# A change to a kernel

A Trainium2 kernel in raw Bass. Each change is traced through the code before it is run; then its result is given, and at the end why.

## The inputs

From the reference program:

~~~python
kernel_name = 'mk_lm_tower_d2_tok_ids256_r4_7c9a2e'
~~~

The reference program's inputs, by name, type and shape:

~~~text
x: int32 [64, 256]
L0_tok_emb_table: float32 [256, 64]
L0_tok_W1: float32 [64, 128]
L0_tok_b1: float32 [64]
L0_tok_W2: float32 [64, 64]
L0_tok_b2: float32 [64]
L0_tok_gamma: float32 [64]
L0_tok_beta: float32 [64]
L0_attn_x_mix: float32 [6, 64]
L0_attn_W_r: float32 [64, 64]
L0_attn_W_k: float32 [64, 64]
L0_attn_W_v: float32 [64, 64]
L0_attn_W_o: float32 [64, 64]
L0_attn_A_w: float32 [64, 64]
L0_attn_B_w: float32 [64, 64]
L0_attn_b_w: float32 [64]
L0_attn_A_a: float32 [64, 64]
L0_attn_B_a: float32 [64, 64]
L0_attn_b_a: float32 [64]
L0_attn_A_g: float32 [64, 128]
L0_attn_B_g: float32 [128, 64]
L0_attn_k_k: float32 [64]
L0_attn_k_a: float32 [64]
L0_attn_r_k: float32 [64]
L0_attn_gn_w: float32 [64]
L0_attn_gn_b: float32 [64]
L0_ffn_gamma: float32 [64]
L0_ffn_beta: float32 [64]
L0_ffn_Wr: float32 [64, 8]
L0_ffn_br: float32 [8]
L0_ffn_W1: float32 [8, 64, 128]
L0_ffn_b1: float32 [8, 128]
L0_ffn_W2: float32 [8, 128, 64]
L0_ffn_b2: float32 [8, 64]
L1_attn_qkv_w: float32 [64, 192]
L1_attn_qkv_b: float32 [192]
L1_attn_proj_w: float32 [64, 64]
L1_attn_proj_b: float32 [64]
L1_ffn_W_gat: float32 [64, 16]
L1_ffn_att_src: float32 [4, 4]
L1_ffn_att_dst: float32 [4, 4]
L1_ffn_b_gat: float32 [16]
L1_ffn_ln_gamma: float32 [16]
L1_ffn_ln_beta: float32 [16]
L1_ffn_W1: float32 [4, 64, 128]
L1_ffn_b1: float32 [4, 128]
L1_ffn_W2: float32 [4, 128, 64]
L1_ffn_b2: float32 [4, 64]
L1_ffn_edge_index: int32 [2, 262144]
~~~

## The kernel

This version passes the check below. Parts that the changes do not touch are left out, as marked.

~~~python
from contextlib import ExitStack
import numpy as np
import concourse.bass as bass
from concourse import mybir
ALU=mybir.AluOpType; ACT=mybir.ActivationFunctionType; AX=mybir.AxisListType
F32=mybir.dt.float32; I32=mybir.dt.int32; U32=mybir.dt.uint32; BF16=mybir.dt.bfloat16
P=128; D=64; M=16384; NT=M//P; EPS=1e-5
HALVES=[(0,slice(0,D)),(1,slice(D,P))]
GI=16
AI=32
T=256; C=64; NC=T//C; LANES=2; ITERS=64//2//LANES
DECAY=-0.6065306597126334
PE_STEPS="xg h0 proj glin vtok zz ss BKt At gtk bon G1 G2 L p2 x2 p4 x4 p8 x8 EE MKV E2 Z0 Z1 W W1T Sp0 O0 U1 Sp1 O1 U2 Sp2 O2 U3 O3 yT wo".split()
ACT_STEPS="h0s xs V th za sgt tw ta sq e1 e2 e3 lnk rn BKs Ats gts bons p2s p4s p8s EEs MKVs E2s Z0s W1Ts S1 S2 S3 Os osq lnv rstd yTs".split()
DVE_STEPS="oneh sg w cs cm a kq ssm kn A R b0 B t1 kp K rk g1 g2 l o d1 d2 d4 d8 Z1 W U1 U2 U3 mu oc var on gw gb bv ob og h".split()
COLS="b_w b_a k_k k_a r_k mr mw mk mv ma mg b_w2 b_a2 nk_a".split()
A_STEPS=dict(pe="xT qkv sc PT pv oT pj".split(), act="xs xTs q ex PTs oTs".split(), dve="kb vb mx sb sm rc on h".split())
G_STEPS=dict(pe="xT hg".split(), act="xs xTs hgs".split(), dve="ms rs md rd".split())
Y_STEPS=dict(pe=["h0","h1","y0","h2","y1","h3","y2","y3"], act=[f"g{e}" for e in range(4)], dve=["b0","b1"])
NE=262144; EC=NE//P
RC=EC
CW=64; NCH=RC//CW; NB=3; FPC=2
OOB=float(1<<20)
BIG=1e30
ROW=24
KBIAS=0x20000000
LOC=11; XL=7
class Lane:
    def __init__(self,banks,pe,act,dve,first):
        self.ps=banks; self.pe=pe; self.act=act; self.dve=dve; self.first=first
def merge_at(j,half):
    start=sum(14+i for i in range(1,j))
    return (start+1+(half*(1+j)))%2
def network():
    steps=[("x",1<<b,1<<lv if lv<LOC else 0) for lv in range(1,LOC+1) for b in range(lv-1,-1,-1)]
    for j in range(1,XL+1):
        steps+=[("sign",j,0),("move",2*j-1,0)]+[("x",16<<b,0) for b in range(j-1,-1,-1)]
        steps+=[("move",2*j,0)]+[("x",1<<b,0) for b in range(LOC-1,-1,-1)]
    return steps
def prog(nc, x, embT_d, w1T_d, tb1_d, w2T_d, rows_d, proj_d, wv_d, ag_d, lora_d, bg_d, wo_d, cols_d,
         gam_d, wr_d, br_d, w1_d, b1_d, w2_d, b2_d, qkv_d, proj1_d, wg_d, att_d, lw1_d, lb1_d, lw2_d, lb2_d, fin_d, edges, out):
    with ExitStack() as ctx:
        sb=lambda n,s,d=F32: ctx.enter_context(nc.sbuf_tensor(n,s,d))
        pt=lambda n,s,d=F32: ctx.enter_context(nc.psum_tensor(n,s,d))
        sem=lambda n: ctx.enter_context(nc.semaphore(n))
# ... lines 46 to 52 stand in the diff
        def bump(off,end):
            at=[off]
            def take(shape,dt=F32):
                n=int(np.prod(shape)); n=n if dt!=BF16 else (n+1)//2
                v=arena[:,at[0]:at[0]+n]; at[0]+=n
                assert at[0]<=end,(at[0],end)
                if dt!=F32: v=v.bitcast(dt)
                if len(shape)==2: v=v.rearrange("p (a b) -> p a b",b=shape[1])
                if len(shape)==3: v=v.rearrange("p (a b c) -> p a b c",b=shape[1],c=shape[2])
                return v
            take.at=at
            return take
        PS=[pt(f"bank{k}",[P,512]) for k in range(8)]
        zero_b=sb("zero_b",[P,P],BF16); rowp_f=sb("rowp_f",[P,1]); rowp_i=sb("rowp_i",[P,1],I32); rowbase=sb("rowbase",[P,1])
        sgn_i=sb("sign_bits",[P,8],I32); sgn=sb("signs",[P,8]); sgm=sb("sign_changes",[P,8])
        thr=sb("node_thresholds",[P,NT],I32); frow=sb("row_firsts_all",[P,P]); piv=sb("pivots",[P,RC//64]); prevk=sb("previous_row_last",[P,1])
        r1=sb("search_a",[P,NT]); r2=sb("search_b",[P,NT]); r3=sb("search_c",[P,NT]); idx1=sb("pivot_row_idx",[P,NT],I32); idx2=sb("key_block_idx",[P,NT],I32)
        endp=sb("end_pos",[P,NT]); startp=sb("start_pos",[P,NT]); none_=sb("no_edges",[P,NT]); sidx=sb("start_idx",[P,NT],I32); eidx=sb("end_idx",[P,NT],I32)
        zrow=sb("zero_word",[1,1]); rowk=sb("row_flags",[P,8]); rowi=sb("row_ints",[P,8],I32); fidx=sb("first_end_idx",[P,1],I32); didx=sb("first_dst_idx",[P,1],I32)
        sorting=bump(S0,TOTAL); K=[sorting([RC]),sorting([RC])]
        late=bump(A0,C0); gidx=late([RC],I32); cont=late([RC]); neg=late([RC]); nodeG=late([NT,ROW]); esf=late([NT,4])
        rowx=late([3,20]); crow=late([2,20]); fixr=late([ROW]); fixw=late([2,4]); dst0=late([ROW]); cT=late([5,P]); cM=late([P+1]); cS=late([P+1]); zfill=bump(11400,C0)([512])
        land2=bump(D0,TOTAL)([NT,32]); land3=bump(A0,C0)([NT,64]); same=bump(3*RC,C0)([RC])
        strm=bump(C0,D0); adx=strm([RC,4]); rch=strm([NB*CW,ROW]).rearrange("p (s c) f -> p s c f",s=NB)
        ee=strm([CW,4]); mm_=strm([CW+1,4]); xe=strm([2*CW,4]).rearrange("p (k c) f -> p k c f",k=2); carry=strm([2,ROW])
        s_ld=sem("edges_loaded"); s_const=sem("constants_ready"); s_v=sem("dve_step"); s_key=sem("keys_ready")
        s_sd=sem("sort_block_ready"); s_st=sem("sort_block_stored"); s_sl=sem("sort_block_loaded")
        s_ks=sem("keys_stored"); s_fr=sem("row_firsts_loaded"); s_i2=sem("search_indices_ready"); s_l2=sem("pivots_gathered"); s_l3=sem("blocks_gathered")
        s_eps=sem("end_positions_ready"); s_ep=sem("end_positions_stored"); s_epl=sem("start_positions_loaded"); s_zf=sem("zeros_for_terms_ready"); s_zs=sem("terms_zeroed")
        s_gi=sem("gather_indices_ready"); s_ads=sem("dst_terms_scattered"); s_adl=sem("dst_terms_loaded"); s_d0=sem("first_dst_gathered")
        s_gat=[sem(f"gathered_{k}") for k in range(NB)]; s_sum=sem("sums_ready"); s_sst=[sem(f"sums_stored_{k}") for k in range(NB)]
        s_xa=sem("exp_arguments_ready"); s_xd=sem("exp_done"); s_ct=sem("carry_ready"); s_cp=sem("carry_transposed"); s_ca=sem("carry_exp_arguments"); s_ce=sem("carry_exp_done")
        s_fg=sem("first_ends_gathered"); s_fw2=sem("first_ends_ready"); s_fs=sem("first_ends_scattered"); s_eg=[sem(f"ends_gathered_{g}") for g in range(NT//32)]
        s_na=sem("node_exp_arguments"); s_ne=sem("node_exp_done")
        front=bump(A0,S0)
# ... lines 88 to 94 left out
        embT=front([256])[0:D]; w1T=front([D])[0:D]; w2T=front([D])[0:D]; tb1=front([1])[0:D]; hT=front([256])[0:D]
# ... lines 96 to 99 left out
        s_tv=sem("table_variance")
        early=bump(front.at[0],S0); dst_i=early([EC],I32); src_i=early([EC],I32)
        L=[]
        for l in range(LANES):
            B=Lane(PS[4*l:4*l+4],sem(f"pe_step_{l}"),sem(f"act_step_{l}"),sem(f"dve_step_{l}"),1); L.append(B)
            B.ld=sem(f"tokens_loaded_{l}"); B.tk=front([512],I32)
# ... lines 106 to 111 left out
            B.dta=front([4,D]); B.dtb=front([4,D]); B.EE=front([2,4,D]); B.E2=front([4,D]); B.Z0=front([4,2,D])
            B.Z1=front([4,2,D]); B.Wy=front([4,2,D]); B.W1T=front([4,D]); B.U=front([4,D]); B.S=front([4,D])
            B.O=front([4,D]); B.oc=front([4,D]); B.osq=front([4,D]); B.st=front([4,4]); B.yT=front([T])
            B.sq=B.osq.rearrange("p c d -> p (c d)"); B.rn=B.yT; B.cm=B.O.rearrange("p c d -> p (c d)")
        s_w=sem("weights_loaded"); s_c=sem("masks_ready"); s_cb=sem("masks_copied"); s_prep=sem("weights_ready");
        s_t=sem("table_matmul"); s_ta=sem("table_act"); s_tt=sem("table_ready"); s_out=sem("out_stored"); s_z=sem("zeros_ready"); s_g=sem("pool_chain")
        col=lambda n: cols[:,COLS.index(n):COLS.index(n)+1]
        STEPS=dict(pe=PE_STEPS,act=ACT_STEPS,dve=DVE_STEPS)
        def mk(eng,me):
            def wait(l,i,*names):
                for e,st,sm in (("pe",PE_STEPS,L[l].pe),("act",ACT_STEPS,L[l].act),("dve",DVE_STEPS,L[l].dve)):
                    at=[st.index(nm.split(":")[1]) for nm in names if nm.split(":")[0]==e]
                    if at: eng.wait_ge(sm,i*len(st)+max(at)+(2 if e=="dve" else 1))
                if me=="pe": nc.tensor.ldweights(zero_b[:,:],tile_position=(0,0))
            return wait
        def c4(t): return t.rearrange("p (c t) -> p c t",c=4)
        halves=HALVES
        s_mc=sem("layer_masks_ready")
        con=bump(D0+4400,S0)
        fgam=con([2]); fwr=con([8]); fbr=con([8]); fw1=con([8,P]); fb1=con([8]); fw2=con([8,D]); fb2=con([D]); i2=con([D])
        con2=bump(D0+5130,S0)
        aw=con2([3*D]); ap=con2([D]); hmask=con2([8]); vmask=con2([2])
        gw=con2([16]); gatt=con2([2,16]); lw1=con2([4,P]); lb1=con2([4]); lw2=con2([4,D]); lb2=con2([4,D])
        iot=sb("iota8",[P,8]); iot_i=sb("iota8_i",[P,8],I32); mk_i=sb("mask_iota",[P,2],I32); mkf=sb("mask_iota_f",[P,2])
        eps=sb("eps",[P,1])
        xn=bump(C0,D0)([NT,D])
        sq=bump(C0+8192,D0)([NT,D])
        lst=sb("ln_stat",[P,4,NT])
# ... lines 140 to 146 stand in the diff
        wfa=take([NT+4,8]); gT=take([8,512])
        FL=[]
# ... lines 149 to 158 stand in the diff
            B.PT=take([4,P]); B.mx=take([8]); B.rs=take([8]); B.o=take([D]); B.oT=take([P])
        GL=lanes("gat",2,4,first=1); take=bump(C0+8192,D0)
        for B in GL:
            B.xs=take([4,D]); B.xT=take([512]); B.tm=take([4,16])
        YL=lanes("ffn1",2,4,first=1); take=bump(D0,D0+5130)
        for B in YL:
            B.xT=take([512]); B.hT=take([2,512]); B.ys=take([2,512])
        s_xst=[sem("xT_stored_0"),sem("xT_stored_1")]; s_tst=[sem("table_stored_0"),sem("table_stored_1")]
        s_xld=[sem("xT_loaded_0"),sem("xT_loaded_1")]; s_yst=[[sem(f"y{q}_stored_{l}") for l in range(2)] for q in range(2)]
        s_fw=sem("layer0_weights_loaded"); s_w2=sem("layer1_weights_loaded"); s_one=sem("ones_rows_ready")
        def need(eng,B,steps,i,*names,gate=False):
            for e,sm in (("pe",B.pe),("act",B.act),("dve",B.dve)):
                at=[steps[e].index(nm.split(":")[1]) for nm in names if nm.split(":")[0]==e]
                if at: eng.wait_ge(sm,i*len(steps[e])+max(at)+1+(B.first if e=="dve" else 0))
        def ended(eng,L,steps,iters):
            for B in L:
                for e,sm in (("pe",B.pe),("act",B.act),("dve",B.dve)):
                    eng.wait_ge(sm,iters*len(steps[e])+(B.first if e=="dve" else 0))
        def four(t): return t.rearrange("p (a b) -> p a b",a=4)
        fin=sb("final_rows",[P,3,16])
        GT=32; NG=NT//GT
        fa_=bump(C0,C0+8192)
        FS=[]
        for k in range(2):
            F=Lane(None,None,None,None,0); FS.append(F)
            F.agg=fa_([GT,16]); F.asq=fa_([GT,16]); F.sc8=fa_([GT,8]); F.m8=fa_([GT,8]); F.mi8=fa_([GT,8],U32); F.mf2=fa_([GT,2]); F.dd=fa_([GT]); F.w12=fa_([GT,2])
            F.q4=fa_([2*GT,4]).rearrange("p (k n) e -> p k n e",k=2); F.wf4=fa_([GT,4]); F.st=fa_([4,GT]); F.nx=fa_([2*GT,4]).rearrange("p (k n) e -> p k n e",k=2); F.den=fa_([GT,4])
        yt=fa_([8,4*D])
        ends=bump(C0+8192+NB*CW*ROW+2048,D0)([NT,ROW])
        fy=bump(S0,TOTAL); yb=[fy([8,4*D]),fy([8,4*D])]
        s_th=sem("gate_difference_ready"); s_tw=sem("gate_tanh_ready"); s_yl=[sem("y_loaded_0"),sem("y_loaded_1")]; s_yu=sem("y_used"); s_fn=sem("tokens_ready"); s_fv=sem("final_variance"); s_fl=sem("final_log"); s_fr2=sem("final_rstd")
        s_fin=sem("final_rows_loaded"); s_ya=sem("y_added")
# ... lines 191 to 193 left out
        sums3=sums_d.rearrange("(p c) f -> p c f",p=P)
        x4=xTd.rearrange("(n p) t -> p n t",p=D); y4=yd.rearrange("(n p) (q f) -> p n q f",p=P,q=2)
        @block.sync
        def _(sp):
            sp.dma_start(dst_i, edges[1].rearrange("(p c) -> p c",p=P)).then_inc(s_ld,16)
            sp.dma_start(src_i, edges[0].rearrange("(p c) -> p c",p=P)).then_inc(s_ld,16)
            sp.dma_start(fin[:,:,:],fin_d).then_inc(s_fin,16)
            sp.wait_ge(s_z,1)
            for q,(d,s) in enumerate([(embT[:,:],embT_d),(w1T[:,:],w1T_d),(w2T[:,:],w2T_d),(tb1[:,:],tb1_d),(rows[:,:,:],rows_d),
                      (raw[0:D,:,0:D],proj_d),(raw[D:P,:,D:P],proj_d),(lora[0:D,:,0:D],lora_d),(lora[D:P,:,D:P],lora_d),
                      (vraw[:,:],wv_d),(graw[0:D,0,:],ag_d),(graw[D:P,1,:],ag_d),(bg[:,:],bg_d),(wo[0:D,0,:],wo_d),(wo[D:P,1,:],wo_d),(cols[:,0:11],cols_d)]):
                sp.dma_start(d,s).then_inc(s_w,16)
            for j in range(1,XL+1):
                for half in range(2):
                    k=merge_at(j,half); n=2*(j-1)+half+1
                    sp.wait_ge(s_sd,n)
                    sp.dma_start(sort2,K[k]).then_inc(s_st,16)
                    sp.wait_ge(s_st,16*n)
                    sp.dma_start(K[1-k].rearrange("p (q l) -> p q l",l=16),sortx).then_inc(s_sl,16)
            sp.wait_ge(s_sd,2*XL+1)
            sp.dma_start(keys2,K[0]).then_inc(s_ks,16)
            sp.dma_start(piv_d,piv[:,:]).then_inc(s_ks,16)
            with nc.allow_non_contiguous_dma(reason="one word per row"):
                sp.dma_start(first_d.unsqueeze(1),piv[:,0:1]).then_inc(s_ks,16)
            sp.dma_start(ep_d[0:1].unsqueeze(0),zrow[:,:]).then_inc(s_ep,16)
            sp.wait_ge(s_ks,48)
            sp.dma_start(frow[:,:],first_d.unsqueeze(0).broadcast_to((P,P))).then_inc(s_fr,16)
            with nc.allow_non_contiguous_dma(reason="one word per row"):
                sp.dma_start(prevk[1:P,:],keys2[0:P-1,RC-1:RC]).then_inc(s_fr,16)
            for l in range(LANES):
                sp.wait_ge(L[l].ld,16*(ITERS+1))
# ... lines 225 to 230 stand in the diff
            sp.wait_ge(s_eps,1)
            with nc.allow_non_contiguous_dma(reason="node order"):
                sp.dma_start(ep_d[1:M+1].rearrange("(t q) -> q t",q=P),endp[:,:]).then_inc(s_ep,16)
                sp.wait_ge(s_ep,32)
                sp.dma_start(startp[:,:],ep_d[0:M].rearrange("(t q) -> q t",q=P)).then_inc(s_epl,16)
            x4=xTd.rearrange("(n p) t -> p n t",p=D)
            t4=tbl.rearrange("(n p) f -> p n f",p=P)
            sp.wait_ge(s_zf,1)
            sp.dma_start(ad_e.rearrange("(p a b) f -> p a (b f)",p=P,a=16),zfill.unsqueeze(1).broadcast_to((P,16,512))).then_inc(s_zs,16)
            with sp.Fori(0,GI) as i:
                for l in range(2):
                    need(sp,GL[l],G_STEPS,i,"act:xTs")
                    sp.dma_start(x4[:,bass.ds(i*2+l,1),:],GL[l].xT[0:D].unsqueeze(1)).then_inc(s_xst[l],16)
                    need(sp,GL[l],G_STEPS,i,"dve:rd")
                    sp.dma_start(t4[:,bass.ds((i*2+l)*4,4),:],nodeG[:,bass.ds((i*2+l)*4,4),:]).then_inc(s_tst[l],16)
            ended(sp,GL,G_STEPS,GI)
            for l in range(2): sp.wait_ge(s_xst[l],16*GI); sp.wait_ge(s_tst[l],16*GI)
            def y_load(i):
                for l in range(2):
                    if i: need(sp,YL[l],Y_STEPS,i-1,"pe:h3")
                    sp.dma_start(YL[l].xT[0:D].unsqueeze(1),x4[:,i*2+l:i*2+l+1,:]).then_inc(s_xld[l],16)
            def y_store(i):
                for q in range(2):
                    for l in range(2):
                        need(sp,YL[l],Y_STEPS,i,f"dve:b{q}")
                        sp.dma_start(y4[:,(i*2+l)*4:(i*2+l)*4+4,q,:],four(YL[l].ys[:,q,:])).then_inc(s_yst[q][l],16)
            y_load(0)
            sp.wait_ge(s_ads,16*NT)
            sp.dma_start(adx,ad_e.rearrange("(p c) f -> p c f",p=P)).then_inc(s_adl,16)
# ... lines 260 to 273 left out
            with sp.Fori(1,NT//16) as i:
# ... lines 275 to 279 left out
        def _(pool):
            G=nc.gpsimd; n=[0]
            def lk(ins):
                n[0]+=1; ins.then_inc(s_g,1); pool.wait_ge(s_g,n[0])
            lk(G.iota(rowp_i[:,:], pattern=[[0,1]], base=0, channel_multiplier=1))
            lk(G.iota(sgn_i[:,:], pattern=[[0,8]], base=0, channel_multiplier=1))
            lk(G.iota(thr[:,:], pattern=[[P,NT]], base=1, channel_multiplier=1))
# ... lines 287 to 302 left out
            lk(aff(ident[:,:],[[1,P]],-1,0,ALU.is_equal))
# ... lines 304 to 313 left out
            for t in range(NT):
                G.indirect_dma_start(out=land2[:,t,:],out_offset=None,in_=piv_d,in_offset=bass.IndirectOffsetOnAxis(ap=idx1[:,t:t+1],axis=0)).then_inc(s_l2,16)
            pool.wait_ge(s_i2,2)
            for t in range(NT):
                G.indirect_dma_start(out=land3[:,t,:],out_offset=None,in_=keysb,in_offset=bass.IndirectOffsetOnAxis(ap=idx2[:,t:t+1],axis=0)).then_inc(s_l3,16)
            pool.wait_ge(s_gi,1); pool.wait_ge(s_zs,16)
            for i in range(GI):
                for l in range(2):
                    need(pool,GL[l],G_STEPS,i,"dve:rd")
                    for t in range((i*2+l)*4,(i*2+l)*4+4):
                        G.indirect_dma_start(out=ad_e,out_offset=bass.IndirectOffsetOnAxis(ap=sidx[:,t:t+1],axis=0),
                            in_=nodeG[:,t,20:24],in_offset=None,bounds_check=NE-1,oob_is_err=False).then_inc(s_ads,16)
# ... lines 326 to 334 left out
            G.indirect_dma_start(out=fixr,out_offset=None,in_=sums_d,in_offset=bass.IndirectOffsetOnAxis(ap=fidx[:,0:1],axis=0)).then_inc(s_fg,16)
            pool.wait_ge(s_fw2,1)
            G.indirect_dma_start(out=sums_d,out_offset=bass.IndirectOffsetOnAxis(ap=fidx[:,0:1],axis=0),in_=fixr,in_offset=None).then_inc(s_fs,16)
            pool.wait_ge(s_fs,16)
            for t in range(NT):
                G.indirect_dma_start(out=ends[:,t,:],out_offset=None,in_=sums_d,in_offset=bass.IndirectOffsetOnAxis(ap=eidx[:,t:t+1],axis=0)).then_inc(s_eg[t//GT],16)
        @block.tensor
        def _(pe):
# ... lines 343 to 347 left out
            for v in range(2):
                r=mm(ps0[1][:,v*D:(v+1)*D],hT[:,v*P:(v+1)*P],w2T[:,:])
# ... lines 350 to 532 left out
            idh=i64
            with pe.Fori(0,ITERS) as i:
                it(i)
            for l in range(LANES): pe.wait_ge(L[l].dve,ITERS*len(DVE_STEPS)+1)
            pe.wait_ge(s_mc,1); pe.wait_ge(s_fw,16*10)
            def turned(g):
                pe.wait_ge(s_xn,g//8+1)
                if g>=2: pe.wait_ge(s_xs,g-1)
                for u in range(4): r=nc.tensor.transpose(PS[g%2][:,u*P:(u+1)*P],xn[:,8*g+2*u:8*g+2*u+2,:].rearrange("p a d -> p (a d)"),ident[:,:])
                r.then_inc(s_xt,1)
            def logits(g):
                pe.wait_ge(s_xs,g+1)
                for u in range(4):
                    for l,s in HALVES: r=mm(PS[(2,6)[g//8]+l][:,(4*(g%8)+u)*8:(4*(g%8)+u+1)*8],xTa[s,4*g+u,:],fwr[s,:])
                r.then_inc(s_lg,1)
            turned(0)
            for g in range(1,NK+1):
                if g<NK: turned(g)
                logits(g-1)
            for b in range(8):
                pe.wait_ge(s_gw,b//4+1)
                if b>=4: pe.wait_ge(s_ws,b-3)
                for k in range(4):
                    for u in range(4):
                        t=8*(2*b+k//2)+2*u+k%2
                        r=mm(PS[(4,5,0,1)[b%4]][32*k:32*k+32,u*P:(u+1)*P],wfa[:,t:t+4,:].rearrange("p a b -> p (a b)"),ident[:,:])
                r.then_inc(s_wt,1)
            pe.wait_ge(s_ws,8); pe.wait_ge(s_xs,NK); pe.wait_ge(s_fc,1)
            LAST=8*NK
            def hidden(l,n):
# ... lines 563 to 572 stand in the diff
                if e==0:
                    if k: pe.wait_ge(B.ha,k)
                    mm(B.ps[3][0:D,:],fb2[s:s+8,:],gT[s:s+8,k//2,:],True,False)
                mm(B.ps[3][o,:],fw2[:,e,:],B.hS[:,n%2,:],e==1,e>=6).then_inc(B.y,1)
            def back(l,k):
                B=FL[l]
                pe.wait_ge(B.ev,k+1)
                for u in range(4): r=mm(B.ps[3][:,u*D:(u+1)*D],B.oT[:,u*P:(u+1)*P],i2)
# ... lines 581 to 592 stand in the diff
            for B in FL: pe.wait_ge(B.ha,NK); pe.wait_ge(B.ge,LAST); pe.wait_ge(B.mu,LAST)
            pe.wait_ge(s_w2,16*8)
            with pe.Fori(0,AI) as i:
                def step(fn,*names):
                    for B in AL:
                        need(pe,B,A_STEPS,i,*names)
                        fn(B).then_inc(B.pe,1)
                def xT(B):
                    pe.wait_ge(B.dve,i*len(A_STEPS["dve"])+1)
                    return mm(B.ps[0][0:D,0:P],B.xs,ident[:,:])
                step(xT,"act:xs")
                def qkv(B):
                    for h,s in HALVES:
                        w=slice(h*D,(h+1)*D)
                        mm(B.ps[0][s,P:P+D],aw[0:D+1,0:D],B.xT[0:D+1,w])
                        mm(B.ps[0][s,P+D:2*P],aw[0:D+1,D:2*D],B.xT[0:D+1,w])
                        for _,s2 in HALVES: r=mm(B.ps[0][s2,2*P+h*D:2*P+(h+1)*D],B.xT[0:D+1,w],aw[0:D+1,2*D:3*D])
                    return r
                step(qkv,"act:xTs")
                step(lambda B: mm(B.ps[1][:,:],B.Q,B.K.rearrange("p h j -> p (h j)")),"act:q","dve:kb")
                def PT(B):
                    for g in range(4): r=mm(B.ps[1][:,g*P:(g+1)*P],B.E[:,2*g:2*g+2,:].rearrange("p a b -> p (a b)"),ident[:,:])
                    return r
                step(PT,"act:ex","dve:sb")
                def pv(B):
                    for h,s in HALVES:
                        for g in range(4):
                            r=mm(B.ps[0][s,384+g*16:384+(g+1)*16],B.PT[:,g,h*D:(h+1)*D],B.V[:,h,g*16:(g+1)*16])
                    return r
                step(pv,"act:PTs","dve:vb")
                step(lambda B: mm(B.ps[0][0:D,0:P],B.o,ident[:,:]),"dve:on")
                step(lambda B: mm(B.ps[0][:,448:512],B.oT[0:D+1],ap[0:D+1]),"act:oTs")
# ... lines 625 to 639 left out
            with pe.Fori(0,GI) as i:
                def h(e,B): return mm(B.ps[e%2][:,:],lw1[0:D,e,:],B.xT[0:D])
                def y(e,B):
                    for t in range(4): r=mm(four(B.ps[2+e//2][:,:])[:,t,(e%2)*D:(e%2+1)*D],B.hT[:,e%2,t*P:(t+1)*P],lw2[:,e,:])
                    return r
                for k,e in [("h",0),("h",1),("y",0),("h",2),("y",1),("h",3),("y",2),("y",3)]:
                    for l,B in enumerate(YL):
# ... lines 647 to 660 left out
        def _(act):
            A=nc.scalar
            act.wait_ge(s_t,1)
            A.activation(hT[:,:],L[0].ps[0][0:D,0:256],ACT.Relu,bias=tb1[:,0:1]).then_inc(s_ta,1)
# ... lines 665 to 672 left out
            for l in range(LANES): act.dma_start(L[l].tk[:,:],xr[l:l+1,:].broadcast_to((P,512))).then_inc(L[l].ld,16)
            def it(i):
# ... lines 675 to 679 left out
                for l in range(LANES):
                    wait(l,i,"dve:oneh")
                    act.dma_start(L[l].tk[:,:],xr[bass.ds((i+1)*LANES+l,1),:].broadcast_to((P,512))).then_inc(L[l].ld,16)
# ... lines 683 to 687 left out
                step(lambda B:A.activation(B.w[:,:],B.ps[1][:,0:T],ACT.Tanh,scale=0.5,bias=col("b_w2")),"pe:zz")
                step(lambda B:A.activation(B.a[:,:],B.ps[1][:,T:2*T],ACT.Tanh,scale=0.5,bias=col("b_a2")),"pe:zz")
# ... lines 690 to 694 left out
                step(lambda B:A.activation(B.rn[:,:],B.rn[:,:],ACT.Exp,scale=-0.5,bias=lnb[:,0:1]),"act:lnk")
# ... lines 696 to 711 left out
                step(lambda B:A.activation(B.st[:,:,2],B.st[:,:,1],ACT.Ln,scale=1.0/D,bias=lnb[:,1:2]),"dve:var")
                step(lambda B:A.activation(B.st[:,:,3],B.st[:,:,2],ACT.Exp,scale=-0.5),"act:lnv")
                step(lambda B:A.copy(B.yT[:,:],B.ps[2][:,T:2*T]),"pe:yT")
            with act.Fori(0,ITERS) as i:
                it(i)
            for l in range(LANES): act.wait_ge(L[l].dve,ITERS*len(DVE_STEPS)+1)
            for l in range(LANES): act.wait_ge(L[l].ld,16*(ITERS+1))
            nl=[0]
            def norm_act(k):
                for c in range(2):
                    h=slice(c*D,(c+1)*D)
                    nl[0]+=1; act.wait_ge(s_la,nl[0])
                    A.activation(sq[:,h,:],xn[:,h,:],ACT.Square).then_inc(s_lb,1)
                    nl[0]+=1; act.wait_ge(s_la,nl[0])
                    A.activation(lst[:,2,h],lst[:,1,h],ACT.Ln,scale=1.0/D,bias=eps[:,0:1]).then_inc(s_lc,1)
                    act.wait_ge(s_lc,nl[0]//2)
                    A.activation(lst[:,3,h],lst[:,2,h],ACT.Exp,scale=-0.5).then_inc(s_lb,1)
            norm_act(0); norm_act(1)
            act.wait_ge(s_fw,16*10)
            for g in range(NK):
                act.wait_ge(s_xt,g+1)
                A.activation(xTa[:,4*g:4*g+4,:].rearrange("p u t -> p (u t)"),PS[g%2][:,:],ACT.Identity,scale=fgam[:,0:1],bias=fgam[:,1:2]).then_inc(s_xs,1)
            for c in range(2):
                act.wait_ge(s_gd,c+1)
                A.activation(dd0,dd0,ACT.Tanh,scale=0.5).then_inc(s_gt,1)
                for b in range(4*c,4*c+4):
                    act.wait_ge(s_wt,b+1)
                    A.copy(gT[:,b,:],PS[(4,5,0,1)[b%4]][:,:]).then_inc(s_ws,1)
            for n in range(8*NK):
                for B in FL:
                    act.wait_ge(B.h,n+1)
                    if n>=2: act.wait_ge(B.mu,n-1)
                    A.activation(B.hT[:,n%2,:],B.ps[n%2][:,:],ACT.Gelu,bias=fb1[:,n%8:n%8+1]).then_inc(B.ge,1)
                if n%8==0 and n or n==8*NK-1:
                    k=n//8-1 if n<8*NK-1 else NK-1
                    for B in FL:
                        act.wait_ge(B.y,8*k+8)
                        if k: act.wait_ge(B.bk,k)
                        A.copy(B.oT,B.ps[3][:,:]).then_inc(B.ev,1)
            for B in FL: act.wait_ge(B.ha,NK)
            norm_act(2)
            s_=slice
            with act.Fori(0,AI) as i:
                def step(fn,*names):
                    for l,B in enumerate(AL):
                        need(act,B,A_STEPS,i,*names)
                        fn(B,l).then_inc(B.act,1)
                def xs(B,l):
                    return A.copy(B.xs.unsqueeze(1),xn[:,bass.ds(i*4+l,1),:])
                step(xs)
                step(lambda B,l:A.copy(B.xT[0:D],B.ps[0][0:D,0:P]),"pe:xT")
                def q(B,l):
                    A.copy(B.Q[0:D,0:D],B.ps[0][0:D,P:P+D]); return A.copy(B.Q[D:P,D:P],B.ps[0][D:P,P:P+D])
                step(q,"pe:qkv")
                step(lambda B,l:A.activation(B.E,B.E,ACT.Exp,scale=8**-0.5),"dve:sb")
                step(lambda B,l:A.copy(B.PT.rearrange("p a b -> p (a b)"),B.ps[1][:,:]),"pe:PT")
                step(lambda B,l:A.copy(B.oT[0:D],B.ps[0][0:D,0:P]),"pe:oT")
            ended(act,AL,A_STEPS,AI)
            norm_act(3)
            def gat(i,first):
                def step(fn,*names):
                    for l,B in enumerate(GL):
                        need(act,B,G_STEPS,i,*names)
# ... lines 775 to 787 left out
            for j in range(NCH):
                for i in range(FPC*j,min(FPC*j+FPC,GI)):
                    for u in range(4):
                        for B in YL:
                            need(act,B,Y_STEPS,i,f"pe:h{u}")
                            A.activation(B.hT[:,u%2,:],B.ps[u%2][:,:],ACT.Gelu,bias=lb1[:,u:u+1]).then_inc(B.act,1)
# ... lines 794 to 799 left out
            for g in range(NG):
# ... lines 801 to 804 left out
                A.activation(F.st[:,2,:],F.st[:,1,:],ACT.Ln,scale=1.0/16,bias=eps[:,0:1]).then_inc(s_fl,1)
# ... lines 806 to 810 left out
        def _(dve):
            V=nc.vector; n=[0]
            def lk(ins):
                n[0]+=1; ins.then_inc(s_v,1); dve.wait_ge(s_v,n[0])
# ... lines 815 to 835 left out
            lk(V.tensor_scalar(mrep[:,3,:],mrep[:,3,:],pb_f[:,0:1],None,ALU.is_equal))
# ... lines 837 to 844 left out
            for q,m in enumerate(["mr","mk","mw","ma"]):
# ... lines 846 to 854 left out
            bc=lambda r: rows[:,r,:].unsqueeze(1).broadcast_to((P,2,D))
            h0=tab[:,:,D:2*D]; xl=tab[:,:,0:D]
            lk(V.tensor_tensor(h0,L[0].ps[1][:,0:2*D].rearrange("p (v d) -> p v d",v=2),bc(0),ALU.add))
            def norm(dst,k):
                lk(V.tensor_reduce(tst[:,2:4],h0,AX.X,ALU.add))
                lk(V.tensor_scalar(tst[:,2:4],tst[:,2:4],1.0/D,None,ALU.mult))
                lk(V.tensor_tensor(dst,h0,tst[:,2:4].unsqueeze(2).broadcast_to((P,2,D)),ALU.subtract))
# ... lines 862 to 865 left out
                lk(V.tensor_tensor(dst,dst,tst[:,0:2].unsqueeze(2).broadcast_to((P,2,D)),ALU.mult))
# ... lines 867 to 874 left out
            r4=lambda t,k: t.unsqueeze(1).broadcast_to((P,4)+tuple(t.shape[1:]))
            s4=lambda t: t.unsqueeze(2).broadcast_to((P,4,D))
# ... lines 877 to 890 left out
            def below(t0,n,w,keys,c,out):
                lk(V.tensor_tensor(c,keys,thf[:,t0:t0+n].unsqueeze(2).broadcast_to((P,n,w)),ALU.is_lt))
                lk(V.tensor_reduce(out[:,t0:t0+n],c,AX.X,ALU.add))
            def sort_step():
# ... lines 895 to 910 left out
                elif k<=len(NET)+PASS:
                    t=(k-len(NET)-1)*NT//PASS; n=NT//PASS
                    dve.wait_ge(s_fr,32)
                    below(t,n,P,frow[:,:].unsqueeze(1).broadcast_to((P,n,P)),K[1].rearrange("p (t w) -> p t w",w=P),r1)
# ... lines 915 to 927 left out
            def it(i):
# ... lines 929 to 932 left out
                def oneh(B,l):
                    dve.wait_ge(B.ld,16*i+16)
                    V.tensor_scalar(B.oneh[:,0,:],B.tk[:,:],ip[:,0:1],None,ALU.is_equal)
                    return V.tensor_scalar(B.oneh[:,1,:],B.tk[:,:],ip[:,1:2],None,ALU.is_equal)
# ... lines 937 to 969 left out
                step(oc,"dve:mu")
# ... lines 971 to 977 left out
                step(lambda B,l:V.tensor_tensor(B.oc[:,:,:],B.oc[:,:,:],B.O[:,:,:],ALU.add),"dve:gb","dve:bv")
                step(lambda B,l:V.tensor_tensor(B.oc[:,:,:],B.oc[:,:,:],B.gt[:,:,:],ALU.mult),"dve:ob"); burst(i,97.0,1)
                step(lambda B,l:V.tensor_tensor(H[:,bass.ds((i*LANES+l)*4,4),:].rearrange("p (h t) d -> p h t d",t=2),B.ps[0][:,T:2*T].rearrange("p (t h d) -> p h t d",t=2,h=2),B.h0[:,:,:].rearrange("p (h t) d -> p h t d",t=2),ALU.add),"pe:wo","act:h0s")
            for i in range(ITERS): it(i)
            while at[0]<SORT: sort_step()
            for l in range(LANES):
                dve.wait_ge(L[l].ld,16*(ITERS+1))
                dve.wait_ge(L[l].pe,ITERS*len(PE_STEPS)); dve.wait_ge(L[l].act,ITERS*len(ACT_STEPS)); dve.wait_ge(L[l].dve,ITERS*len(DVE_STEPS)+1)
            lk(V.memset(eps[:,:],EPS))
            dve.wait_ge(s_mc,1)
            lk(V.tensor_copy(iot[:,:],iot_i[:,:]))
            nl=[0]; nb=[0]
            def norm(src,dst,each=None):
                for c in range(2):
                    h=slice(c*D,(c+1)*D); row=lambda k: lst[:,k,h].unsqueeze(2).broadcast_to((P,D,D))
                    lk(V.tensor_reduce(lst[:,0,h],src[:,h,:],AX.X,ALU.add))
                    V.scalar_tensor_tensor(out=dst[:,h,:],in0=row(0),scalar=-1.0/D,in1=src[:,h,:],op0=ALU.mult,op1=ALU.add).then_inc(s_la,1)
                    nl[0]+=1; nb[0]+=1; dve.wait_ge(s_la,nl[0]); dve.wait_ge(s_lb,nb[0])
                    V.tensor_reduce(lst[:,1,h],sq[:,h,:],AX.X,ALU.add).then_inc(s_la,1)
                    nl[0]+=1; nb[0]+=1; dve.wait_ge(s_lb,nb[0])
                    last=V.tensor_tensor(dst[:,h,:],dst[:,h,:],row(3),ALU.mult)
                    if each is None: lk(last)
                    else: last.then_inc(each,1); dve.wait_ge(each,c+1)
            norm(H[:,:,:],xn)
            b4=lambda t: t.unsqueeze(1).broadcast_to((P,4)+tuple(t.shape[1:]))
            norm(xn,xn,s_xn)
            V.tensor_scalar(iom,iot[:,:],-8.0,None,ALU.add)
# ... lines 1005 to 1013 stand in the diff
            for c in range(2):
                dve.wait_ge(s_lg,8*c+8)
                for l in range(2): last=V.tensor_tensor(lgs.rearrange("p (v l) e -> p v l e",l=2)[:,:,l,:],PS[(2,6)[c]+l][:,0:256].rearrange("p (t e) -> p t e",e=8),fbr.unsqueeze(1).broadcast_to((P,GC//2,8)),ALU.add)
                lk(last)
                for lv,m,q in ((lgs,m1,q0),(lg2,m2,q1)):
                    lk(V.tensor_reduce(m,lv,AX.X,ALU.max))
                    lk(V.tensor_tensor(t8,lv,g8(m),ALU.is_equal))
                    lk(V.tensor_tensor(t8,t8,r8(iom),ALU.mult))
                    lk(V.tensor_reduce(i1,t8,AX.X,ALU.min))
                    lk(V.tensor_tensor(q,r8(iom),g8(i1),ALU.is_equal))
                    if q is q0: lk(V.scalar_tensor_tensor(out=lg2,in0=q,scalar=-BIG,in1=lgs,op0=ALU.mult,op1=ALU.add))
                V.tensor_tensor(dd0,m1,m2,ALU.subtract).then_inc(s_gd,1)
                dve.wait_ge(s_gt,c+1)
                V.tensor_scalar(w12[:,0,:],dd0,0.5,0.5,ALU.mult,ALU.add)
                lk(V.tensor_scalar(w12[:,1,:],dd0,-0.5,0.5,ALU.mult,ALU.add))
                V.tensor_tensor(q0,q0,g8(w12[:,0,:]),ALU.mult)
                lk(V.tensor_tensor(q1,q1,g8(w12[:,1,:]),ALU.mult))
                V.tensor_tensor(wfa[:,c*GC:(c+1)*GC,:],q0,q1,ALU.add).then_inc(s_gw,1)
                dve.wait_ge(s_gw,c+1)
            for x in range(8*NK+1):
                for l,B in enumerate(FL):
                    if x%8==1 and x>1 or x==8*NK:
                        k=x//8-1
                        dve.wait_ge(B.bk,k+1)
# ... lines 1038 to 1046 stand in the diff
            lk(V.tensor_scalar(mk_i[:,1:2],mk_i[:,0:1],63,3,ALU.bitwise_and,ALU.logical_shift_right))
            lk(V.tensor_scalar(mk_i[:,0:1],mk_i[:,0:1],6,None,ALU.logical_shift_right))
            lk(V.tensor_copy(mkf[:,:],mk_i[:,:]))
            V.tensor_scalar(hmask,iot[:,:],mkf[:,1:2],None,ALU.is_equal)
            V.tensor_scalar(vmask,iot[:,0:2],mkf[:,0:1],None,ALU.is_equal)
            for B in AL:
                V.memset(B.xT[D:D+1],1.0); V.memset(B.oT[D:D+1],1.0)
                V.memset(B.Q[0:D,D:P],0.0); V.memset(B.Q[D:P,0:D],0.0).then_inc(B.dve,1)
            for B in AL: dve.wait_ge(B.dve,1)
            dve.wait_ge(s_w2,16*8)
            h8=lambda t: t.unsqueeze(2).broadcast_to((P,8,D))
            sc=lambda B: B.ps[1][:,:].rearrange("p (h j) -> p h j",h=8)
            def prepare(i):
                ki=K[0].bitcast(I32); kd=K[1].bitcast(I32)
                if i==13:
                    dve.wait_ge(s_l2,16*NT)
                    below(0,NT,32,land2,land2,r2)
                    lk(V.tensor_scalar(r1[:,:],r1[:,:],32.0,-1.0,ALU.mult,ALU.add))
                    lk(V.tensor_tensor(r2[:,:],r2[:,:],r1[:,:],ALU.add))
                    lk(V.tensor_scalar(r2[:,:],r2[:,:],0.0,None,ALU.max))
                    V.tensor_copy(idx2[:,:],r2[:,:]).then_inc(s_i2,1)
                if i==24:
                    dve.wait_ge(s_l3,16*NT)
                    below(0,NT,64,land3,land3,r3)
                    lk(V.tensor_scalar(r2[:,:],r2[:,:],64.0,None,ALU.mult))
                    lk(V.tensor_tensor(endp[:,:],r2[:,:],r3[:,:],ALU.add))
                    lk(V.tensor_scalar(r1[:,:],endp[:,:],-1.0,0.0,ALU.add,ALU.max))
                    V.tensor_copy(eidx[:,:],r1[:,:]).then_inc(s_eps,1)
# ... lines 1075 to 1081 left out
                if i==27:
                    V.tensor_copy(rowk[:,2:3],rowi[:,0:1])
                    lk(V.tensor_tensor(cont[:,1:RC],kd[:,1:RC],kd[:,0:RC-1],ALU.is_equal))
                if i==28: lk(V.tensor_scalar(neg,cont,-1.0,BIG,ALU.add,ALU.mult))
                if i==29: lk(V.tensor_scalar(same,kd,rowk[:,0:1],None,ALU.is_equal))
                if i==30: lk(V.tensor_reduce(rowk[:,1:2],same,AX.X,ALU.add))
                if i==31:
                    dve.wait_ge(s_epl,16)
                    V.tensor_tensor(none_[:,:],startp[:,:],endp[:,:],ALU.is_equal)
                    V.tensor_tensor(rowk[:,3:4],rowk[:,2:3],rowk[:,0:1],ALU.is_equal)
# ... lines 1092 to 1103 left out
            for i in range(AI):
                prepare(i)
                def step(fn,*names):
                    for l,B in enumerate(AL):
                        need(dve,B,A_STEPS,i,*names)
                        fn(B,l).then_inc(B.dve,1)
                step(lambda B,l:V.tensor_tensor(B.K,B.ps[0][:,P+D:2*P].unsqueeze(1).broadcast_to((P,8,D)),h8(hmask),ALU.mult),"act:q")
                def vb(B,l):
                    v=lambda t: t.rearrange("p (g e d) -> p g e d",g=8,e=2)
                    return V.tensor_tensor(v(B.V.rearrange("p w f -> p (w f)")),v(B.ps[0][:,2*P:3*P]),vmask.unsqueeze(1).unsqueeze(3).broadcast_to((P,8,2,8)),ALU.mult)
# ... lines 1114 to 1118 left out
                step(lambda B,l:V.tensor_tensor(B.o.rearrange("p (h d) -> p h d",h=8),B.ps[0][:,384:448].rearrange("p (h d) -> p h d",h=8),B.rs.unsqueeze(2).broadcast_to((P,8,8)),ALU.mult),"pe:pv","dve:rc")
                def hh(B,l):
                    v=H[:,bass.ds(i*4+l,1),:]
                    return V.tensor_tensor(v,v,B.ps[0][:,448:512].unsqueeze(1),ALU.add)
# ... lines 1123 to 1126 left out
            with dve.Fori(0,GI) as i:
                def step(fn,*names):
                    for l,B in enumerate(GL):
# ... lines 1130 to 1132 left out
                for k,(m,r_) in enumerate((("hgs","ms"),("hgs","md"))):
# ... lines 1134 to 1141 left out
            def bias1(i):
                for q in range(2):
                    for l,B in enumerate(YL):
# ... lines 1145 to 1149 left out
            for j in range(NCH):
# ... lines 1151 to 1166 left out
                lk(V.tensor_tensor(xe[:,0],mm_[:,0:CW,:],neg[:,cs].unsqueeze(2).broadcast_to((P,CW,4)),ALU.add))
# ... lines 1168 to 1172 left out
                lk(V.tensor_tensor(h4,h4,xe[:,1].unsqueeze(3).broadcast_to((P,CW,4,4)),ALU.mult))
# ... lines 1174 to 1180 left out
            V.tensor_copy(rowx[:,1,0:16].rearrange("p (g e) -> p g e",e=4),cr[:,20:24].unsqueeze(2).broadcast_to((P,4,4)))
            V.tensor_copy(rowx[:,1,16:20],cr[:,20:24])
            V.tensor_copy(rowx[:,2,:],rowk[:,6:7].broadcast_to((P,20))).then_inc(s_ct,1)
# ... lines 1184 to 1202 left out
            f4=lambda t: t.rearrange("p (g e) -> p g e",e=4); w4=lambda k: fixw[:,k,:].unsqueeze(2).broadcast_to((P,4,4))
# ... lines 1204 to 1209 left out
            for g in range(NG):
                F=FS[g%2]; ts=slice(g*GT,(g+1)*GT)
                E=ends[:,ts,:]; G4=nodeG[:,ts,:]
                g4=lambda t: t.rearrange("p n (g e) -> p n g e",g=4); x4_=lambda t: t.unsqueeze(3).broadcast_to((P,GT,4,4))
                r16=lambda k: fin[:,k,:].unsqueeze(1).broadcast_to((P,GT,16)); c16=lambda k: F.st[:,k,:].unsqueeze(2).broadcast_to((P,GT,16))
                e4=lambda t: t.unsqueeze(2).broadcast_to((P,GT,4))
# ... lines 1216 to 1250 left out
                for k in range(2): last=V.tensor_tensor(F.q4[:,k],iot[:,0:4].unsqueeze(1).broadcast_to((P,GT,4)),e4(F.mf2[:,:,k]),ALU.is_equal)
# ... lines 1252 to 1256 left out
                for u in range(GT//8):
                    k=g*(GT//8)+u; b=k%2
                    dve.wait_ge(s_yl[b],16*(k//2)+16)
                    V.tensor_tensor(ey(yt),ey(yb[b]),F.wf4[:,u*8:u*8+8,:].unsqueeze(3).broadcast_to((P,8,4,D)),ALU.mult).then_inc(s_yu,1)
# ... lines 1261 to 1267 left out
def kernel(**q):
# ... lines 1269 to 1275 left out
    rep=lambda v: _np.broadcast_to(v,(128,)+v.shape)
# ... lines 1277 to 1298 left out
~~~

## The check

Each version is built for the chip and then run in the instruction-level simulator with its race detector on. The run must end, and the outputs must be finite and agree with the reference within bounds. A version can fail by a data race, a semaphore race, a deadlock, NaN or inf, wrong values, a read of memory that it has not written, or a refusal by the build. The simulator fills memory that was never written with NaN and refuses most reads of bytes that still belong to an earlier tile.

## Change 1, to the kernel above

~~~diff
--- before.py
+++ after.py
@@ -46,7 +46,7 @@
         dram=lambda n,s,d=F32: nc.dram_tensor(n,s,d,kind="Internal").ap()
         xTd=dram("xT_d",(32*D,512)); tbl=dram("node_table",(M,ROW)); yd=dram("expert_out",(M,4*D))
         keys_d=dram("sorted_keys",(NE,)); sort_d=dram("sort_exchange",(NE,)); piv_d=dram("row_pivots",(P,RC//64)); first_d=dram("row_firsts",(P,))
-        ep_d=dram("end_positions",(M+1,)); ad_e=dram("edge_dst_terms",(NE,4)); sums_d=dram("sums_sorted",(NE,ROW))
+        ep_d=dram("end_positions",(M+1,)); ad_e=dram("edge_dst_terms",(NE,4)); gates_d=dram("gate_rows",(4,8,8,512)); sums_d=dram("sums_sorted",(NE,ROW))
         H=sb("h_res",[P,NT,D]); ident=sb("ident",[P,P]); ones_f=sb("ones_f",[P,P])
         A0=0; C0=12164; D0=31620; TOTAL=42300; S0=TOTAL-2*RC
         arena=sb("arena",[P,TOTAL])
@@ -140,7 +140,8 @@
         s_la=sem("norm_to_act"); s_lb=sem("norm_from_act"); s_lc=sem("norm_log")
         def lanes(pref,n,banks,first=0):
             return [Lane(PS[l*banks:(l+1)*banks],sem(f"{pref}_pe_{l}"),sem(f"{pref}_act_{l}"),sem(f"{pref}_dve_{l}"),first) for l in range(n)]
-        big=bump(A0,C0); xTa=big([NT//2,P]); sel=big([8,P])
+        big=bump(A0,C0); xTa=big([NT//2,P])
+        GB=bump(C0+8192,D0)([2,3,512])
         take=bump(C0+8192,D0)
         GC=NT//2; lgs=take([GC,8]); t8=take([GC,8]); q0=take([GC,8]); q1=take([GC,8]); lg2=take([GC,8])
         m1=take([GC]); m2=take([GC]); i1=take([GC]); dd0=take([GC]); w12=take([2,GC]); iom=take([8]); pm_i=take([1],I32); pm=take([1])
@@ -149,10 +150,10 @@
         for l in range(2):
             B=Lane(PS[4*l:4*l+4],None,None,None,0); FL.append(B)
             B.hT=big([2,512]); B.hS=take([2,512]); B.oT=take([512])
-            B.h,B.g,B.y,B.bk=(sem(f"ffn0_{n}_{l}") for n in ("hidden","gates_spread","summed","turned_back"))
+            B.h,B.g,B.y,B.bk=(sem(f"ffn0_{n}_{l}") for n in ("hidden","gates_loaded","summed","turned_back"))
             B.ge,B.ev,B.mu,B.ha=(sem(f"ffn0_{n}_{l}") for n in ("gelu","sum_copied","gated","added"))
         s_xn=sem("ffn0_norm_half"); s_xt=sem("ffn0_turned"); s_xs=sem("ffn0_turned_copied"); s_lg=sem("ffn0_logits"); s_gd=sem("ffn0_gate_difference"); s_gt=sem("ffn0_gate_tanh")
-        s_gw=sem("ffn0_gates"); s_wt=sem("ffn0_gates_turned"); s_ws=sem("ffn0_gates_copied"); s_fc=sem("ffn0_constants"); NK=NT//8
+        s_gw=sem("ffn0_gates"); s_wt=sem("ffn0_gates_turned"); s_ws=sem("ffn0_gates_copied"); s_fc=sem("ffn0_constants"); s_gs=sem("gate_rows_stored"); NK=NT//8
         AL=lanes("attn1",4,2,first=1); take=bump(C0+8192,D0)
         for B in AL:
             B.xs=take([D]); B.xT=take([P]); B.Q=take([P]); B.K=take([8,D]); B.V=take([2,D]); B.E=take([8,D])
@@ -225,6 +226,14 @@
                 sp.wait_ge(L[l].dve,ITERS*len(DVE_STEPS)+1); sp.wait_ge(L[l].pe,ITERS*len(PE_STEPS)); sp.wait_ge(L[l].act,ITERS*len(ACT_STEPS))
             for dst,src in [(fgam,gam_d),(fwr,wr_d),(fbr,br_d),(fw1,w1_d),(fb1,b1_d),(fw2,w2_d)]+[(fb2[32*k:32*k+8],b2_d) for k in range(4)]:
                 sp.dma_start(dst,src).then_inc(s_fw,16)
+            sp.wait_ge(s_ws,8)
+            for q in range(4): sp.dma_start(gates_d[q],gT[32*q:32*q+8]).then_inc(s_gs,16)
+            sp.wait_ge(s_gs,64)
+            for n in range(8*NK):
+                for l,B in enumerate(FL):
+                    k=n//8; q=(k%2)*2+l
+                    if n>=3: sp.wait_ge(B.mu,n-2)
+                    sp.dma_start(GB[:,l,n%3,:],gates_d[q,n%8:n%8+1,k//2,:].broadcast_to((P,512))).then_inc(B.g,16)
             for B in FL: sp.wait_ge(B.ha,NK); sp.wait_ge(B.y,8*NK)
             for dst,src in [(aw[0:D+1],qkv_d),(ap[0:D+1],proj1_d),(gw[0:D],wg_d),(gatt,att_d),(lw1[0:D],lw1_d),(lb1,lb1_d),(lw2,lw2_d),(lb2,lb2_d)]:
                 sp.dma_start(dst,src).then_inc(s_w2,16)
@@ -563,10 +572,6 @@
                 B=FL[l]; s=HALVES[l][1]
                 if n>=2: pe.wait_ge(B.ge,n-1)
                 mm(B.ps[n%2][:,:],fw1[s,n%8,:],xTa[s,4*(n//8):4*(n//8)+4,:].rearrange("p u t -> p (u t)")).then_inc(B.h,1)
-            def spread(l,n):
-                B=FL[l]; k=n//8; s=32*((k%2)*2+l)
-                if n: pe.wait_ge(B.mu,n)
-                mm(B.ps[2][:,:],sel[s:s+8,n%8,:],gT[s:s+8,k//2,:]).then_inc(B.g,1)
             def summed(l,n):
                 B=FL[l]; e=n%8; k=n//8; s=32*((k%2)*2+l); o=HALVES[e%2][1]
                 pe.wait_ge(B.mu,n+1)
@@ -581,12 +586,10 @@
                 r.then_inc(B.bk,1)
             for n in range(2):
                 for l in range(2): hidden(l,n)
-            for l in range(2): spread(l,0)
             for n in range(LAST):
                 for l in range(2):
                     if n%8==0 and n: back(l,n//8-1)
                     summed(l,n)
-                    if n+1<LAST: spread(l,n+1)
                 for l in range(2):
                     if n+2<LAST: hidden(l,n+2)
             for l in range(2): back(l,NK-1)
@@ -1005,9 +1008,7 @@
             V.memset(wfa[:,NT:NT+4,:],0.0)
             V.tensor_copy(i2[0:D],ident[0:D,0:D]); V.tensor_copy(i2[D:P],ident[D:P,D:P])
             lk(V.tensor_scalar(pm_i,rowp_i[:,:],31,None,ALU.bitwise_and))
-            lk(V.tensor_copy(pm,pm_i))
-            lk(V.tensor_scalar(t8[:,0,:],iot[:,:],pm[:,0:1],None,ALU.is_equal))
-            V.tensor_copy(sel,t8[:,0,:].unsqueeze(2).broadcast_to((P,8,P))).then_inc(s_fc,1)
+            V.tensor_copy(pm,pm_i).then_inc(s_fc,1)
             dve.wait_ge(s_fc,1)
             dve.wait_ge(s_fw,16*10)
             g8=lambda t: t.unsqueeze(2).broadcast_to((P,GC,8)); r8=lambda t: t.unsqueeze(1).broadcast_to((P,GC,8))
@@ -1038,9 +1039,9 @@
                         v=H[:,8*k:8*k+8,:].rearrange("p (u a) d -> p u a d",a=2)[:,:,l,:]
                         V.tensor_tensor(v,v,B.ps[3][:,0:256].rearrange("p (u d) -> p u d",u=4),ALU.add).then_inc(B.ha,1)
                     if x<8*NK:
-                        dve.wait_ge(B.ge,x+1); dve.wait_ge(B.g,x+1)
+                        dve.wait_ge(B.ge,x+1); dve.wait_ge(B.g,16*(x+1))
                         if x>=2: dve.wait_ge(B.y,x-1)
-                        V.tensor_tensor(B.hS[:,x%2,:],B.hT[:,x%2,:],B.ps[2][:,:],ALU.mult).then_inc(B.mu,1)
+                        V.tensor_tensor(B.hS[:,x%2,:],B.hT[:,x%2,:],GB[:,l,x%3,:],ALU.mult).then_inc(B.mu,1)
             for B in FL: dve.wait_ge(B.ha,NK); dve.wait_ge(B.y,8*NK); dve.wait_ge(B.bk,NK); dve.wait_ge(B.ge,8*NK); dve.wait_ge(B.ev,NK)
             norm(H[:,:,:],xn)
             V.memset(eps[:,:],EPS)
~~~

### Trace

1. Hunks in order.
   - DRAM: `gates_d` (4,8,8,512) is added.
   - Arena: `sel` leaves `big`. `GB=bump(C0+8192,D0)([2,3,512])` appears at the same start as `take`.
   - `B.g` keeps one semaphore per lane under a new name. `s_gs` is new.
   - SP queue: waits for `s_ws`, stores four blocks of `gT`, then runs 128 trips with a broadcast load per lane into `GB[:,l,n%3,:]`, each adding 16 to `B.g`.
   - PE: `spread` goes, with its `B.g` increment and its `B.mu` wait.
   - DVE: `sel` and its `t8` mask go, and `s_fc` moves to the `pm` copy.
   - DVE: the multiply reads `GB[:,l,x%3,:]` and waits for `16*(x+1)`.

2. Space and aliasing. `GB` takes 2*3*512=3072 words from 20356. In `take`, five buffers of 512 words make 2560, `m1,m2,i1,dd0` bring that to 2816, `w12` to 2944, `iom` to 2952, and `pm_i,pm` to 2954. `wfa` then has 1056 words, to 4010, `gT` 4096, to 8106, and two lanes of 1024+512 end at 11178. The limit D0-C0-8192 is 11264, so the unchanged total still fits. `GB` covers everything up to word 118 of `wfa` and stops short of `gT`. Can a load overwrite live gate scratch? SP first does `sp.wait_ge(s_ws,8)`. That value comes from ACT copies that follow `s_wt` 8, which PE raises after reading all of `wfa`. PE got there through `s_gw` 2, after DVE's last use of `q0`, `q1` and `w12`. ACT's `dd0` tanh lies before the copies too. The chain closes the aliasing.

3. `sq` starts at the same address. Its earlier uses, in the two norms, precede the gates. The later norm starts after `dve.wait_ge(B.ha,NK)` and `dve.wait_ge(B.y,8*NK)`, and ACT's square waits on `s_la`. PE's `summed` waits on `B.mu`, so all multiplies are over by then. No overlap there.

4. `big`: `xTa` is 64*128=8192 words, and `hT` moves from 9216 to 8192 for lane 0, ending for both lanes at 10240, under 12164. Earlier contents belong to the token phase. ACT reaches the gelu only through waits on that phase's DVE counts and on PE's `B.h`; PE itself waits for `L[l].dve`. The `hT` move brings no visible conflict.

5. Indices. PE turns `t=8*(2*b+k//2)+2*u+k%2` into rows 32k..32k+31, with the expert in the first eight. The removed `spread` used rows `s=32*((k%2)*2+l)`, row n%8, block k//2. The new load reads `gates_d[q,n%8:n%8+1,k//2,:]` with q=(k%2)*2+l. For n=0, lane 0: q=0, expert 0, block 0. For n=77: k=9, q=2+l, expert 5, block 4. For n=127: k=15, q=2+l, expert 7, block 7. All in range and the same values. Shapes: `gT[32*q:32*q+8]` is (8,8,512), as is `gates_d[q]`; the load's source is (1,512) broadcast to (128,512), a repeating source, which is allowed. `GB` is in SBUF, so the multiply stays legal.

6. DRAM write before read. Four stores add 16 each to `s_gs`, and SP waits for 64, the full total, before the first load. No subset of increments can reach 64, so this closes.

7. Slot reuse. For n=3, slot 0 was read by the multiply x=0, which brings `B.mu` to 1; SP waits for n-2=1. For n=50 the wait is 48, and x=47 used slot 2, as 50%3=2 does. For n=127 the wait is 125, and x=124 used slot 1. Write after read is ordered.

8. Deadlock. DVE at x needs load x, which needs `B.mu` x-2 only. PE's `hidden(n)` needs `B.ge` n-1, and `summed(n)` needs `B.mu` n+1. DVE's other needs are `B.ge` x+1 and `B.y` x-1. Each points to an earlier trip, so there is no cycle. Removing `spread` drops `pe.wait_ge(B.mu,n)`, which protected `ps[2]`, a bank this loop no longer writes. `s_fc` is still incremented once, and PE still waits for 1.

9. Does the wait for load x identify load x? Per lane, n=0, 1 and 2 are issued with no wait between them, since `if n>=3` guards it. All three add 16 to the same `B.g`. DVE's first wait is `dve.wait_ge(B.g,16*(x+1))`, 16 for x=0. The Trainium skill's page DMA: Bandwidth & Descriptors says a DMA's increment of 16 is the sum of up to sixteen SDMA engines finishing independently, that completion is not first-in-first-out per issuing engine, and that a wait can pass when a later DMA's early completions fill the count. It asks for one semaphore per in-flight slot. So 16 may come from the load into slot 1, or from a mixture, while slot 0 is incomplete.

10. Could another line make the increments sequential? SP waits only on `B.mu` between loads, never on `B.g`. At n=3 it needs `B.mu`≥1, and by then loads 1 and 2 may still be in flight; load 3 joins them while DVE waits for 32. At the end, loads 125 to 127 can likewise be outstanding together, with the wait at 16*126. The `B.ge` wait orders nothing about DMA. Nothing closes the question.

11. Comparison with the printed waits elsewhere: `B.ld` has a single load in flight; `s_gs`, `s_ks` and `s_l2` wait for totals; `s_gat`, `s_yl` and `s_yst` have one semaphore per slot. Only the new ring uses intermediate counts with several loads in flight.

12. Weighing. Values, space and slot reuse hold. The one fault is the shared `B.g`, present from the first wait: different increments can satisfy it, and the DVE read of `GB` slot 0 is then unordered with its load. The ambiguous wait is met before the read behind it, so a semaphore race is the likelier report, with a data race on `GB` second. A pass would require the simulator to treat one queue's loads as completing in order.

Verdict before the run: it fails with a semaphore race (chance of passing: 13 in 100).

### Result

The version failed with a semaphore race.

~~~text
SemaphoreRace: DVE (I-17241) waits for semaphore $167 ffn0_gates_loaded_0 >= 16, which can be met by SP (I-160) (incremented it to 16) and also by SP (I-164) (incremented it to 48): on hardware the wait may pass after either.
~~~

## Trying a fix

Step 9 found this fault: the loads for n=0 and n=2 (SP I-160 and I-164, reaching 16 and 48) both add to `ffn0_gates_loaded_0`, so DVE's wait for 16 fits either. Each ring slot needs its own semaphore, on both lanes, with a count per slot.

~~~diff
--- before.py
+++ after.py
@@ -151,5 +151,6 @@
             B=Lane(PS[4*l:4*l+4],None,None,None,0); FL.append(B)
             B.hT=big([2,512]); B.hS=take([2,512]); B.oT=take([512])
-            B.h,B.g,B.y,B.bk=(sem(f"ffn0_{n}_{l}") for n in ("hidden","gates_loaded","summed","turned_back"))
+            B.h,B.y,B.bk=(sem(f"ffn0_{n}_{l}") for n in ("hidden","summed","turned_back"))
+            B.g=[sem(f"ffn0_gates_loaded_{l}_{k}") for k in range(3)]
             B.ge,B.ev,B.mu,B.ha=(sem(f"ffn0_{n}_{l}") for n in ("gelu","sum_copied","gated","added"))
         s_xn=sem("ffn0_norm_half"); s_xt=sem("ffn0_turned"); s_xs=sem("ffn0_turned_copied"); s_lg=sem("ffn0_logits"); s_gd=sem("ffn0_gate_difference"); s_gt=sem("ffn0_gate_tanh")
@@ -234,5 +235,5 @@
                     k=n//8; q=(k%2)*2+l
                     if n>=3: sp.wait_ge(B.mu,n-2)
-                    sp.dma_start(GB[:,l,n%3,:],gates_d[q,n%8:n%8+1,k//2,:].broadcast_to((P,512))).then_inc(B.g,16)
+                    sp.dma_start(GB[:,l,n%3,:],gates_d[q,n%8:n%8+1,k//2,:].broadcast_to((P,512))).then_inc(B.g[n%3],16)
             for B in FL: sp.wait_ge(B.ha,NK); sp.wait_ge(B.y,8*NK)
             for dst,src in [(aw[0:D+1],qkv_d),(ap[0:D+1],proj1_d),(gw[0:D],wg_d),(gatt,att_d),(lw1[0:D],lw1_d),(lb1,lb1_d),(lw2,lw2_d),(lb2,lb2_d)]:
@@ -1040,5 +1041,5 @@
                         V.tensor_tensor(v,v,B.ps[3][:,0:256].rearrange("p (u d) -> p u d",u=4),ALU.add).then_inc(B.ha,1)
                     if x<8*NK:
-                        dve.wait_ge(B.ge,x+1); dve.wait_ge(B.g,16*(x+1))
+                        dve.wait_ge(B.ge,x+1); dve.wait_ge(B.g[x%3],16*(x//3+1))
                         if x>=2: dve.wait_ge(B.y,x-1)
                         V.tensor_tensor(B.hS[:,x%2,:],B.hT[:,x%2,:],GB[:,l,x%3,:],ALU.mult).then_inc(B.mu,1)
~~~

Slot x%3 reaches 16*(x//3+1) only through load x. Load x+3 is issued after `B.mu` reaches x+1, and that multiply follows DVE's wait, so its increments are ordered after it. All three loads may stay in flight. The patch adds four semaphores; from $167 the printed later ones reach about 240, so the limit of 256 should hold, though left-out lines could take some. A second fault hidden by the first is the other risk; the space and aliasing chains recount clean, so a pass is likely. Chance of passing: 87 in 100.

The patched version passed the check.

The run confirms that one semaphore per ring slot, counted by `16*(x//3+1)`, passes the check; the patched version was not run on a chip. The patch cures the fault on both lanes and keeps three loads in flight, for four more semaphores. "Each ring slot needs its own semaphore" is too strict: a wait on `B.g` for `16*n` before load n would also order the counts, giving up the overlap of loads.

## Why change 1 failed

The deciding rule comes from the Trainium skill's page DMA: Bandwidth & Descriptors: DMAs in flight on one semaphore can fill an intermediate count before the earlier one has landed. That page reports stale reads on trn2, so a chip could give wrong values, with DVE reading `GB` before its row lands (not run). Before the change, `spread` raised `B.g` by one matmul at a time, after `pe.wait_ge(B.mu,n)`.

The trace in hindsight. The trace's verdict was right, and steps 9 and 10 decided it and hold.

Step 8 has false words. "DVE's other needs are `B.ge` x+1 and `B.y` x-1" omits `dve.wait_ge(B.bk,k+1)` at x=9, 17 and so on. The "only" in "which needs `B.mu` x-2 only" is false too: every load follows SP's waits for `s_ws` 8 and `s_gs` 64, and each lane's load also stands behind the other lane's earlier waits in SP's queue. "Each points to an earlier trip" is also wrong: `B.ge` x+1 is the gelu of trip x itself, and `summed(n)` waits for multiply n. The printed order still shows no cycle, and the patched version ran to its end.

Step 11's "Only the new ring" rests partly on left-out waits, such as those on `s_xld`. The data race on `GB` that step 12 ranked second was not reported; the patched version orders those reads by slot.

To carry over. When a ring of buffers filled by DMA lets several loads fly at once, check that every intermediate wait can be met only by the load it names; a guard on slot reuse does not ensure that, while one semaphore per slot, its next load held until the previous one was consumed, does.
